# Initial credits on the staging and attention-output semaphores, with the matching wait thresholds across the SP, Pool, Activation and PE streams

A Trainium2 kernel in raw Bass, reviewed for correctness before it was run.

## The reference

~~~python
import numpy as np
import jax
import jax.numpy as jnp
def _softmax(x, axis=-1):
    return jax.nn.softmax(x, axis=axis)
def _gelu(x):
    return jax.nn.gelu(x, approximate=True)
def _silu(x):
    return jax.nn.silu(x)
def _sigmoid(x):
    return jax.nn.sigmoid(x)
def _layernorm(x, axis=-1, eps=1e-05):
    m = jnp.mean(x, axis=axis, keepdims=True)
    v = jnp.var(x, axis=axis, keepdims=True)
    return (x - m) / jnp.sqrt(v + eps)
def _scatter_add(tgt, idx, src, axis=0):
    return tgt.at[idx].add(src)
def _segment_sum(src, seg, n):
    return jax.ops.segment_sum(src, seg, n)
kernel_name = 'mk_xattn_ffn_d1_seqx_r4_b8bc81'
def setup_inputs(seed: int=0):
    np.random.seed(seed)
    _w = jnp.asarray
    def _rec_inputs():
        import jax
        import jax.numpy as jnp
        _rk = jax.random.key(seed)
        x = -0.0005207 + 1.001 * jax.random.normal(jax.random.fold_in(_rk, 1), (8, 112, 1024), jnp.float32)
        _lenS = 112 - jax.random.randint(jax.random.fold_in(_rk, 7), (8,), 0, max(1, 112 // 4) + 1, jnp.int32)
        _lenS2 = 375 - jax.random.randint(jax.random.fold_in(_rk, 8), (8,), 0, max(1, 375 // 4) + 1, jnp.int32)
        _ctx_4096P = jax.random.normal(jax.random.fold_in(_rk, 11), (8, 16, 1024), jnp.float32)
        _ctx_4096c = jax.random.dirichlet(jax.random.fold_in(_rk, 511), 0.3 * jnp.ones((16,), jnp.float32), (8, 375))
        _ctx_4096t = jnp.einsum('bsk,bkd->bsd', _ctx_4096c, _ctx_4096P)
        _ctx_4096t = _ctx_4096t * jax.lax.rsqrt(jnp.mean(jnp.square(_ctx_4096t)) + 1e-12) * 0.953939
        ctx_4096 = -0.00010331 + 0.999899 * (_ctx_4096t + 0.3 * jax.random.normal(jax.random.fold_in(_rk, 611), (8, 375, 1024), jnp.float32))
        return (x, ctx_4096)
    x, ctx_4096 = _rec_inputs()
    def _L0_xattn_setup():
        import jax, jax.numpy as jnp
        import numpy as np
        import math
        HIDDEN = 1024
        N_HEADS = 32
        HEAD_DIM = 128
        N_KV_HEADS = 4
        N_GROUPS = N_HEADS // N_KV_HEADS
        key = jax.random.key(seed)
        ks = jax.random.split(key, 6)
        B, NL, S = (8, 64, 1024)
        latents = jax.random.normal(ks[0], (B, NL, HIDDEN), dtype=jnp.float32)
        context = jax.random.normal(ks[1], (B, S, HIDDEN), dtype=jnp.float32)
        scale = 1.0 / math.sqrt(HIDDEN)
        Wq = jax.random.normal(ks[2], (HIDDEN, N_HEADS * HEAD_DIM), dtype=jnp.float32) * scale
        Wk = jax.random.normal(ks[3], (HIDDEN, N_KV_HEADS * HEAD_DIM), dtype=jnp.float32) * scale
        Wv = jax.random.normal(ks[4], (HIDDEN, N_KV_HEADS * HEAD_DIM), dtype=jnp.float32) * scale
        Wo = jax.random.normal(ks[5], (N_HEADS * HEAD_DIM, HIDDEN), dtype=jnp.float32) * scale
        return {'latents': latents, 'context': context, 'Wq': Wq, 'Wk': Wk, 'Wv': Wv, 'Wo': Wo}
    _L0_xattn_all = _L0_xattn_setup()
    _L0_xattn_in = {k: v for k, v in _L0_xattn_all.items() if k in ('Wq', 'Wk', 'Wv', 'Wo')}
    del _L0_xattn_all
    def _L0_ffn_setup():
        import jax, jax.numpy as jnp
        import numpy as np
        HID, INT, LAT, NE, K = (1024, 2048, 512, 8, 2)
        LN_EPS = 1e-05
        def _layernorm(x, gamma, beta):
            mu = jnp.mean(x, axis=-1, keepdims=True)
            var = jnp.var(x, axis=-1, keepdims=True)
            return (x - mu) * jax.lax.rsqrt(var + LN_EPS) * gamma + beta
        key = jax.random.key(seed)
        ks = jax.random.split(key, 8)
        s = lambda d: 1.0 / np.sqrt(d)
        return {'hidden_states': jax.random.normal(ks[0], (4, 512, HID), jnp.float32), 'gate_w': jax.random.normal(ks[1], (HID, NE), jnp.float32) * s(HID), 'up_w': jax.random.normal(ks[2], (HID, INT), jnp.float32) * s(HID), 'down_w': jax.random.normal(ks[3], (INT, HID), jnp.float32) * s(INT), 'fc1_w': jax.random.normal(ks[4], (HID, LAT), jnp.float32) * s(HID), 'fc2_w': jax.random.normal(ks[5], (LAT, HID), jnp.float32) * s(LAT), 'expert_w': jax.random.normal(ks[6], (LAT, LAT), jnp.float32), 'ln_gamma': jnp.ones((HID,), jnp.float32), 'ln_beta': jnp.zeros((HID,), jnp.float32)}
    _L0_ffn_all = _L0_ffn_setup()
    _L0_ffn_in = {k: v for k, v in _L0_ffn_all.items() if k in ('gate_w', 'up_w', 'down_w', 'fc1_w', 'fc2_w', 'expert_w', 'ln_gamma', 'ln_beta')}
    del _L0_ffn_all
    return {'x': x, 'ctx_4096': ctx_4096, 'L0_xattn_Wq': _L0_xattn_in['Wq'], 'L0_xattn_Wk': _L0_xattn_in['Wk'], 'L0_xattn_Wv': _L0_xattn_in['Wv'], 'L0_xattn_Wo': _L0_xattn_in['Wo'], 'L0_ffn_gate_w': _L0_ffn_in['gate_w'], 'L0_ffn_up_w': _L0_ffn_in['up_w'], 'L0_ffn_down_w': _L0_ffn_in['down_w'], 'L0_ffn_fc1_w': _L0_ffn_in['fc1_w'], 'L0_ffn_fc2_w': _L0_ffn_in['fc2_w'], 'L0_ffn_expert_w': _L0_ffn_in['expert_w'], 'L0_ffn_ln_gamma': _L0_ffn_in['ln_gamma'], 'L0_ffn_ln_beta': _L0_ffn_in['ln_beta']}
def reference(x, ctx_4096, L0_xattn_Wq, L0_xattn_Wk, L0_xattn_Wv, L0_xattn_Wo, L0_ffn_gate_w, L0_ffn_up_w, L0_ffn_down_w, L0_ffn_fc1_w, L0_ffn_fc2_w, L0_ffn_expert_w, L0_ffn_ln_gamma, L0_ffn_ln_beta):
    import jax
    import jax.numpy as jnp
    def _L0_xattn_ref(latents, context, Wq, Wk, Wv, Wo):
        import jax, jax.numpy as jnp
        import numpy as np
        import math
        HIDDEN = 1024
        N_HEADS = 32
        HEAD_DIM = 128
        N_KV_HEADS = 4
        N_GROUPS = N_HEADS // N_KV_HEADS
        b, q_len, _ = latents.shape
        kv_len = q_len + context.shape[1]
        hidden_states = jnp.concatenate([context, latents], axis=1)
        q = (latents @ Wq).reshape(b, q_len, N_KV_HEADS, N_GROUPS, HEAD_DIM)
        k = (hidden_states @ Wk).reshape(b, kv_len, N_KV_HEADS, HEAD_DIM)
        v = (hidden_states @ Wv).reshape(b, kv_len, N_KV_HEADS, HEAD_DIM)
        scale = 1.0 / math.sqrt(HEAD_DIM)
        scores = jnp.einsum('bqhgd,bkhd->bhgqk', q, k) * scale
        attn = jax.nn.softmax(scores.astype(jnp.float32), axis=-1).astype(q.dtype)
        out = jnp.einsum('bhgqk,bkhd->bqhgd', attn, v)
        out = out.reshape(b, q_len, N_HEADS * HEAD_DIM)
        return out @ Wo
    def _L0_ffn_ref(hidden_states, gate_w, up_w, down_w, fc1_w, fc2_w, expert_w, ln_gamma, ln_beta):
        import jax, jax.numpy as jnp
        import numpy as np
        HID, INT, LAT, NE, K = (1024, 2048, 512, 8, 2)
        LN_EPS = 1e-05
        def _layernorm(x, gamma, beta):
            mu = jnp.mean(x, axis=-1, keepdims=True)
            var = jnp.var(x, axis=-1, keepdims=True)
            return (x - mu) * jax.lax.rsqrt(var + LN_EPS) * gamma + beta
        logits = jnp.einsum('bsh,he->bse', hidden_states, gate_w)
        routing_weights, selected_experts = jax.lax.top_k(logits, K)
        h = jax.nn.relu(jnp.einsum('bsh,hi->bsi', hidden_states, up_w)) ** 2
        shared_out = jnp.einsum('bsi,ih->bsh', h, down_w)
        x_latent = jnp.einsum('bsh,hl->bsl', hidden_states, fc1_w)
        expert_out = jnp.einsum('bsl,lm->bsm', x_latent, expert_w)
        moe_out = expert_out * jnp.sum(routing_weights, axis=-1, keepdims=True)
        routed_out = jnp.einsum('bsl,lh->bsh', moe_out, fc2_w)
        return _layernorm(shared_out + routed_out, ln_gamma, ln_beta)
    x = x + _L0_xattn_ref(_layernorm(x, axis=-1), ctx_4096, L0_xattn_Wq, L0_xattn_Wk, L0_xattn_Wv, L0_xattn_Wo)
    x = x + _L0_ffn_ref(_layernorm(x, axis=-1), L0_ffn_gate_w, L0_ffn_up_w, L0_ffn_down_w, L0_ffn_fc1_w, L0_ffn_fc2_w, L0_ffn_expert_w, L0_ffn_ln_gamma, L0_ffn_ln_beta)
    return x
_drawn_inputs = setup_inputs
def setup_inputs(seed=0):
    import zlib
    import numpy as np
    out = dict(_drawn_inputs(seed))
    spreads = {'L0_ffn_ln_gamma': (1.0, 0.2), 'L0_ffn_ln_beta': (0.0, 0.1)}
    factors = {}
    for name, (base, spread) in spreads.items():
        noise = np.random.default_rng([zlib.crc32(name.encode()), seed]).standard_normal(out[name].shape)
        drawn = base * np.exp(spread * noise) if base else spread * noise
        out[name] = jnp.asarray(drawn.astype(out[name].dtype))
    for name, factor in factors.items():
        out[name] = (out[name] * factor).astype(out[name].dtype)
    return out
~~~

## The kernel before

This version passed the check below.

Parts that the change does not touch are left out, as marked.

~~~python
from contextlib import ExitStack
import concourse.bass as bass
from concourse import mybir
F32 = mybir.dt.float32
F32R = mybir.dt.float32r
ALU = mybir.AluOpType
ACT = mybir.ActivationFunctionType
AX = mybir.AxisListType
P = 128
B, SQ, HID = 8, 112, 1024
SC = 375
NH, NKV, D = 32, 4, 128
G = NH // NKV
INT, LAT, NE = 2048, 512, 8
KEYS = SC + SQ
KP = 488
KT = KP // 4
ROWS = B * SQ
RT = ROWS // P
HALF = ROWS // 2
NK = HID // P
QC = G * SQ
QT = QC // P
QA = 4 * P
SLAB = NK * P
SCALE = float(D) ** -0.5
EPS = 1e-5
T_Q = 0
T_WO = T_Q + NH
T_FC1 = T_WO + NKV * NK
T_EXP = T_FC1 + LAT // P
T_FC2 = T_EXP + LAT // P // 2
T_FFN = T_FC2 + HID // P // 2
N_SLABS = T_FFN + 4 * NK
C_LN1 = 0
C_Q = C_LN1 + 2 * RT
C_KV = C_Q + 2 * NH
C_WO = C_KV + 8 * B
C_LN2 = C_WO + NKV * 2 * NK
C_FC1 = C_LN2 + 4 * RT
C_GATE = C_FC1 + 2 * (LAT // P)
C_EXP = C_GATE + 5
C_FC2 = C_EXP + 2 * (LAT // P)
C_FFN = C_FC2 + 2 * NK
C_LN3 = C_FFN + 8 * NK
C_END = C_LN3 + 2 * RT
H_LN1 = 0
H_Q = H_LN1 + 2 * RT
H_KV = H_Q + 2 * NH
H_LN2 = H_KV + 8 * B
H_FC1 = H_LN2 + 2 * RT
H_EXP = H_FC1 + 2 * (LAT // P)
H_FFN = H_EXP + 2 * (LAT // P)
L_EXP = 0
L_FFN = L_EXP + 2 * (LAT // P)
LN2_GROUPS = [(what, r - (what == "n"), h) for r in range(RT + 1) for what in "yn" for h in range(2)
              if 0 <= r - (what == "n") < RT]
def xattn_ffn(nc, x, ctxT, slabs, wkv, gate, gamma, beta, out):
    with ExitStack() as top:
        def sb(name, cols, dt=F32):
            return top.enter_context(nc.sbuf_tensor(name, [P, cols], dt))
        def sem(name):
            return top.enter_context(nc.semaphore(name))
        def sems(name, n):
            return [sem(f"{name}{j}") for j in range(n)]
        def dram(name, shape):
            return nc.dram_tensor(name, shape, F32).ap()
        xt_d = dram("xt_scratch", (B, P, 2, NK, SQ))
        q_d = dram("q_scratch", (NKV * B, P, 2, G, SQ))
        k_d = dram("k_scratch", (NKV, B, P, 2 * KP))
        v_d = dram("v_scratch", (NKV, B, KT, 2, 4, D))
        k_f = k_d.rearrange("h b p c -> (h b) p c")
        v_f = v_d.rearrange("h b p l t d -> (h b) p (l t d)")
        q_f = q_d.rearrange("n p l g s -> n p (l g s)")
        x2_d = dram("x2_beta_scratch", (ROWS, HID))
        RA = sb("act_region", 2 * 2 * NK * KP, F32R)
        RB = sb("mid_region", 16384, F32R)
        RC = sb("slab_split", 4 * SLAB, F32R)
        RD = sb("small_region", 2048, F32R)
        RAW = sb("slab_raw", 2 * SLAB)
        FB = sb("tile_region", 4096)
        YR = sb("y_region", NK * ROWS)
        ident = sb("ident", P)
        ones = sb("ones", P)
        gate_raw = sb("gate_raw", NK * NE)
        small = sb("small", 224)
        def part(t, at, n):
            return t[:, at:at + n]
        XT = [part(RA, l * NK * ROWS, NK * ROWS).rearrange("p (k n) -> p k n", k=NK) for l in range(2)]
        AT = [part(RA, l * NK * ROWS, NK * ROWS).rearrange("p (b g s) -> p b g s", b=B, g=G) for l in range(2)]
        ATf = [part(RA, l * NK * ROWS, NK * ROWS).rearrange("p (b c) -> p b c", b=B) for l in range(2)]
        HT = [[part(RA, (2 * j + l) * NK * KP, NK * KP).rearrange("p (k n) -> p k n", k=NK)
               for l in range(2)] for j in range(2)]
        PIECE = 2 * 512
        WKV = [[part(RB, (2 * j + l) * PIECE, PIECE) for l in range(2)] for j in range(8)]
        QST = [[part(RB, 12 * PIECE + (2 * s + l) * ROWS, ROWS) for l in range(2)] for s in range(2)]
        PT = [part(RB, l * 4 * QC, 4 * QC).rearrange("p (t n) -> p t n", t=4) for l in range(2)]
        at = 8 * QC
        QB = [part(RB, at + s * 2 * QC, 2 * QC) for s in range(2)]
        at += 4 * QC
        KB = [part(RB, at + s * 2 * KP, 2 * KP) for s in range(2)]
        at += 4 * KP
        VB = [part(RB, at + s * 8 * D, 8 * D) for s in range(2)]
        IN = [part(RB, l * NK * ROWS, NK * ROWS).rearrange("p (k n) -> p k n", k=NK) for l in range(2)]
        WS = [[part(RC, (2 * s + l) * SLAB, SLAB) for l in range(2)] for s in range(2)]
        KVST = [[part(RD, (2 * s + l) * 512, 512) for l in range(2)] for s in range(2)]
        GT = [part(RD, l * NK * P, NK * P).rearrange("p (k n) -> p k n", k=NK) for l in range(2)]
        RAWS = [part(RAW, s * SLAB, SLAB) for s in range(2)]
        PRAW = [part(FB, s * PIECE, PIECE) for s in range(3)] * 2 + [part(YR, s * PIECE, PIECE) for s in range(2)]
        CRAW = part(FB, 0, NK * SC).rearrange("p (k n) -> p k n", k=NK)
        PR = [part(FB, i * KP, KP) for i in range(QT)]
        XIN = [part(FB, s * HID, HID) for s in range(2)]
        XN = part(FB, 2 * HID, HID)
        BETA = part(FB, 3 * HID, HID)
        RWREP = part(FB, 0, QC).rearrange("p (r n) -> p r n", r=RT)
        LGT = part(FB, ROWS, ROWS)
        RWB = part(FB, 2048, ROWS)
        RELU = part(FB, 3008, HALF)
        SQT = part(FB, 3456, HALF)
        GAMMA = part(FB, 0, HID)
        XB = [part(FB, (1 + s) * HID, HID) for s in range(2)]
        CEN = part(FB, 3 * HID, HID)
        X7 = YR[:, :].rearrange("p (r n) -> p r n", r=RT)
        Y = YR[:, :].rearrange("p (k n) -> p k n", k=NK)
        stats = small[:, 0:12]
        mv = small[:, 16:16 + 2 * RT].rearrange("p (r c) -> p r c", c=2)
        sd = small[:, 32:32 + RT]
        rs = small[:, 40:40 + RT]
        negmax = small[:, 48:48 + QT]
        rowsum = small[:, 56:56 + QT]
        rrow = small[:, 64:64 + QT]
        rw = small[:, 72:72 + RT]
        lg = small[:, 80:80 + RT * NE]
        top8 = small[:, 144:144 + RT * NE]
        bank = [top.enter_context(nc.psum_tensor(f"bank{j}", [P, 512], F32)) for j in range(8)]
        GB = [bank[7], bank[3], bank[4], bank[5]]
        SB, TB, AV = bank[0:3], bank[3:5], bank[5:7]
# ... lines 138 to 144 left out
        s_xt = sem("xt_stored")
        s_qst = sems("q_stored", 2)
        s_kvst = sems("kv_stored", 2)
        s_qk = sems("qk_loaded", 2)
        s_v = sems("v_loaded", 2)
# ... lines 150 to 177 left out
        s_pth = sem("pT_hi")
        s_ptl = sem("pT_lo")
        s_av = sem("av_done")
        s_avh = sem("av_hi")
        s_avl = sem("av_lo")
        s_zero = sem("y_zeroed")
        s_gz = sem("gate_zeroed")
# ... lines 185 to 194 left out
        def _(sp):
# ... lines 196 to 206 left out
                sp.dma_start(PRAW[j], wkv[j]).then_inc(s_piece[j % 3], 16)
            sp.wait_ge(s_ev, C_Q)
            for l in range(2):
                for b in range(B):
                    sp.dma_start(xt_d[b, :, l], f32(XT[l][:, :, b * SQ:(b + 1) * SQ])).then_inc(s_xt, 16)
            for j in range(6, 8):
                sp.dma_start(PRAW[j], wkv[j]).then_inc(s_piece[j - 3], 16)
            sp.wait_ge(s_plo, 6)
            sp.dma_start(CRAW, ctxT[0]).then_inc(s_ctx, 16)
            with sp.Fori(0, NKV) as kv:
                for g in range(G):
                    m, s = kv * G + g, g % 2
                    slab_raw(T_Q + m + 2, s, T_Q + m)
                    sp.wait_ge(s_ev, C_Q + 2 * m + 2)
                    for l in range(2):
                        sp.dma_start(q_d[bass.ds(kv * B, B), :, l, g, :].rearrange("b p s -> p b s"),
                                     f32(QST[s][l]).rearrange("p (b s) -> p b s", b=B)).then_inc(s_qst[s], 16)
            def latents(b, j):
                for l in range(2):
                    sp.dma_start(f32(HT[j][l][:, :, SC:KEYS]), xt_d[b, :, l]).then_inc(s_lat[j], 16)
            def kv_batch(b, j, more):
                if more:
                    sp.wait_ge(s_mm, C_KV + 8 * b)
                    latents(b + 1, 1 - j)
                    sp.wait_ge(s_clo, b + 1)
                    sp.dma_start(CRAW, ctxT[b + 1]).then_inc(s_ctx, 16)
                for u in range(8):
                    s = u % 2
                    sp.wait_ge(s_ev, C_KV + 8 * b + u + 1)
                    if u < 4:
                        dst, src = k_d[u, b], part(RD, s * 1024, 1024)
                        sp.dma_start(dst.rearrange("p (l c) -> p l c", l=2),
                                     f32(src).rearrange("p (l c) -> p l c", l=2)[:, :, 0:KP]).then_inc(s_kvst[s], 16)
                    else:
                        for l in range(2):
                            sp.dma_start(v_d[:, b, :, l, u - 4, :].rearrange("h p d -> p h d"),
                                         f32(KVST[s][l])[0:KT, :].rearrange("p (h d) -> p h d", h=NKV)
                                         ).then_inc(s_kvst[s], 16)
            sp.wait_ge(s_mm, C_KV)
            sp.wait_ge(s_xt, 16 * 2 * B)
            latents(0, 0)
            with sp.Fori(0, B // 2 - 1) as i:
                for j in range(2):
                    kv_batch(2 * i + j, j, True)
            kv_batch(B - 2, 0, True)
            kv_batch(B - 1, 1, False)
            def load_qk(n, s):
                sp.dma_start(f32(QB[s]), q_f[n]).then_inc(s_qk[s], 16)
                sp.dma_start(f32(KB[s]), k_f[n]).then_inc(s_qk[s], 16)
            def load_v(n, s):
                sp.dma_start(f32(VB[s])[0:KT, :], v_f[n]).then_inc(s_v[s], 16)
            sp.wait_ge(s_mm, C_WO)
            for s in range(2):
                sp.wait_ge(s_qst[s], 16 * 2 * NH // 2)
                sp.wait_ge(s_kvst[s], 16 * B * (2 + 4))
            for n in range(2):
                load_qk(n, n)
                load_v(n, n)
            def attention_loads(n, s):
                sp.wait_ge(s_s, QT * n)
                load_qk(n + 1, 1 - s)
                sp.wait_ge(s_av, 2 * n)
                load_v(n + 1, 1 - s)
            def wo_loads(kv):
                with sp.Fori(0, NK // 2) as i:
                    for s in range(2):
                        t = T_WO + kv * NK + 2 * i + s
                        slab_raw(t + 2, s, t)
            with sp.Fori(0, NKV - 1) as kv:
                with sp.Fori(0, B // 2) as i:
                    for j in range(2):
                        attention_loads(kv * B + 2 * i + j + 1, 1 - j)
                wo_loads(kv)
            with sp.Fori(0, B // 2 - 1) as i:
                for j in range(2):
                    attention_loads((NKV - 1) * B + 2 * i + j + 1, 1 - j)
            sp.wait_ge(s_t, QT * NKV * B)
            sp.dma_start(BETA, beta.partition_broadcast(P)).then_inc(s_misc, 16)
            sp.dma_start(gate_raw[:, :], gate).then_inc(s_misc, 16)
            for s in range(2):
                sp.dma_start(XIN[s], x[s * P:(s + 1) * P, :]).then_inc(s_xin[s], 16)
            wo_loads(NKV - 1)
            for r in range(RT):
                sp.wait_ge(s_x2b, r + 1)
                sp.dma_start(x2_d[r * P:(r + 1) * P, :], XIN[r % 2]).then_inc(s_x2st[r % 2], 16)
                if r + 2 < RT:
                    sp.wait_ge(s_x2st[r % 2], 16 * (r // 2 + 1))
                    sp.dma_start(XIN[r % 2], x[(r + 2) * P:(r + 3) * P, :]).then_inc(s_xin[r % 2], 16)
            with sp.Fori(0, (N_SLABS - T_FC1) // 2 - 1) as i:
                for s in range(2):
                    t = T_FC1 + 2 * i + s
                    slab_raw(t + 2, s, t)
            sp.wait_ge(s_lo, L_FFN + 4 * NK)
            for s in range(2):
                sp.wait_ge(s_x2st[s], 16 * ((RT + 1 - s) // 2))
            sp.dma_start(GAMMA, gamma.partition_broadcast(P)).then_inc(s_gamma, 16)
            for r in range(RT):
                s = r % 2
                if r >= 2:
                    sp.wait_ge(s_out[s], 16 * (r // 2))
                sp.dma_start(XB[s], x2_d[r * P:(r + 1) * P, :]).then_inc(s_xin[s], 16)
                if r >= 1:
                    sp.wait_ge(s_o, r)
                    sp.dma_start(out[(r - 1) * P:r * P, :], XB[1 - s]).then_inc(s_out[1 - s], 16)
            sp.wait_ge(s_o, RT)
            sp.dma_start(out[(RT - 1) * P:RT * P, :], XB[(RT - 1) % 2]).then_inc(s_out[(RT - 1) % 2], 16)
            for s in range(2):
                sp.wait_ge(s_out[s], 16 * ((RT + 1 - s) // 2))
        @block.gpsimd
        def _(pool):
            pool.memset(ident[:, :], 0.0).then_inc(s_const, 1)
            pool.memset(ones[:, :], 1.0).then_inc(s_const, 1)
            pool.wait_ge(s_const, 2)
            pool.affine_select(out=ident[:, :], in_=ident[:, :], compare_op=ALU.not_equal, fill=1.0, base=0,
                               pattern=[[-1, P]], channel_multiplier=1).then_inc(s_const, 1)
            def slab_lo(t, s):
                pool.wait_ge(s_whi, t + 1)
                pool.tensor_tensor(WS[s][1], RAWS[s], f32(WS[s][0]), ALU.subtract).then_inc(s_wlo, 1)
            def slabs_lo(t0, n):
                with pool.Fori(0, n // 2) as i:
                    for j in range(2):
                        slab_lo(t0 + 2 * i + j, 1 - j)
            def ctx_lo(b, j):
                pool.wait_ge(s_chi, b + 1)
                pool.tensor_tensor(HT[j][1][:, :, 0:SC], CRAW, f32(HT[j][0][:, :, 0:SC]),
                                   ALU.subtract).then_inc(s_clo, 1)
            slab_lo(0, 0)
            slabs_lo(1, NH)
            pool.wait_ge(s_mm, C_KV)
            pool.wait_ge(s_xt, 16 * 2 * B)
            for j in range(2):
                for l in range(2):
                    pool.memset(f32(HT[j][l][:, :, KEYS:KP]), 0.0).then_inc(s_pad, 1)
            with pool.Fori(0, B // 2) as i:
                for j in range(2):
                    ctx_lo(2 * i + j, j)
            pool.wait_ge(s_plo, 8)
            pool.memset(YR[:, :], 0.0).then_inc(s_zero, 1)
            pool.wait_ge(s_clo, B)
            pool.memset(FB[:, 0:QT * KP].rearrange("p (i c) -> p i c", i=QT)[:, :, KEYS:KP], 0.0).then_inc(s_zero, 1)
            for s in range(2):
                pool.wait_ge(s_kvst[s], 16 * B * (2 + 4))
            pool.memset(f32(RD[:, :]), 0.0).then_inc(s_gz, 1)
            def p_normalise(n):
                for i in range(QT):
                    pool.wait_ge(s_rec, QT * n + i + 1)
                    pool.tensor_tensor(PR[i], PR[i], rrow[:, i:i + 1].broadcast_to([P, KP]),
                                       ALU.mult).then_inc(s_pn, 1)
            p_normalise(0)
            with pool.Fori(0, NKV - 1) as kv:
                with pool.Fori(0, B) as i:
                    p_normalise(kv * B + i + 1)
                slabs_lo(T_WO + 1 + kv * NK, NK)
            with pool.Fori(0, B - 1) as i:
                p_normalise((NKV - 1) * B + i + 1)
            slabs_lo(T_WO + 1 + (NKV - 1) * NK, NK)
            pool.wait_ge(s_misc, 32)
            for r in range(RT):
                pool.wait_ge(s_xn, RT + r + 1)
                pool.tensor_tensor(XIN[r % 2], XIN[r % 2], BETA, ALU.add).then_inc(s_x2b, 1)
            slabs_lo(T_FC1 + 1, N_SLABS - T_FC1 - 2)
            slab_lo(N_SLABS - 1, 1)
        @block.scalar
        def _(act):
            def slab_hi(t, s, c):
                act.wait_ge(s_raw[s], 16 * (t // 2 + 1) if isinstance(t, int) else t[1])
                act.wait_ge(s_mm, c)
                act.activation(WS[s][0], RAWS[s], ACT.Copy).then_inc(s_whi, 1)
            def loads(t0, i):
                return (None, 16 * (t0 // 2 + 1) + 16 * i)
            def hi(c, dst, src, scale=1.0):
                act.wait_ge(s_mm, c + 1)
                act.activation(dst, src, ACT.Copy, scale=scale).then_inc(s_hi, 1)
            def sqrt_var(r, n):
                act.wait_ge(s_agg, n + 1)
                act.activation(sd[:, r:r + 1], mv[:, r, 1:2], ACT.Sqrt, bias=eps_ap).then_inc(s_sd, 1)
            def xt_hi(r, h, c):
                hi(c, XT[0][:, 4 * h:4 * h + 4, r * P:(r + 1) * P],
                   gb(c)[:, :].rearrange("p (k n) -> p k n", k=4))
            eps_ap = small[:, 208:209]
            act.wait_ge(s_link, 1)
            slab_hi(0, 0, 0)
            for r in range(RT + 1):
                if r < RT:
                    sqrt_var(r, r)
                if r >= 1:
                    for h in range(2):
                        xt_hi(r - 1, h, C_LN1 + 2 * (r - 1) + h)
            for j in range(6):
                act.wait_ge(s_piece[j % 3], 16 * (j // 3 + 1))
                act.activation(WKV[j][0], PRAW[j], ACT.Copy).then_inc(s_phi, 1)
            with act.Fori(0, NH // 2) as i:
                for s in range(2):
                    m = 2 * i + s
                    slab_hi(loads(T_Q + 2 * s, i), 1 - s, C_Q + 2 * m)
                    act.wait_ge(s_qst[s], 32 * i)
                    for h in range(2):
                        c = C_Q + 2 * s + h
                        hi(C_Q + 2 * m + h, QST[s][0][:, h * HALF:(h + 1) * HALF], gb(c)[:, 0:HALF], SCALE)
            for s in range(2):
                act.wait_ge(s_qst[s], 16 * 2 * NH // 2)
            for j in range(6, 8):
                act.wait_ge(s_piece[j - 3], 16)
                act.activation(WKV[j][0], PRAW[j], ACT.Copy).then_inc(s_phi, 1)
            def ctx_hi(b, j, c):
                act.wait_ge(s_ctx, 16 * (b + 1))
                act.wait_ge(s_mm, c)
                act.activation(HT[j][0][:, :, 0:SC], CRAW, ACT.Copy).then_inc(s_chi, 1)
            def kv_hi(b, j, before, more):
                if more:
                    ctx_hi(b + 1, 1 - j, C_KV + 8 * b)
                for u in range(8):
                    s, c = u % 2, C_KV + u
                    p, n = (P, KP) if u < 4 else (KT, 512)
                    act.wait_ge(s_kvst[s], before + [0, 0, 16, 16, 32, 32, 64, 64][u])
                    hi(C_KV + 8 * b + u, KVST[s][0][0:p, 0:n], gb(c)[0:p, 0:n])
            act.wait_ge(s_xt, 16 * 2 * B)
            ctx_hi(0, 0, C_KV)
            with act.Fori(0, B // 2 - 1) as i:
                for j in range(2):
                    kv_hi(2 * i + j, j, (2 * i + j) * 96, True)
            kv_hi(B - 2, 0, (B - 2) * 96, True)
            kv_hi(B - 1, 1, (B - 1) * 96, False)
            def exp(n, i):
                act.wait_ge(s_max, QT * n + i + 1)
                act.activation(PR[i][:, 0:KEYS], SB[i % 3][:, 0:KEYS], ACT.Exp, bias=negmax[:, i:i + 1],
                               accum_out=rowsum[:, i:i + 1]).then_inc(s_exp, 1)
            def attention(n, b, scores, av):
                for i in range(QT):
                    if av:
                        act.wait_ge(s_t, QT * (n - 1) + i + 1)
                        act.activation(PT[0][0:KT, :, i * P:(i + 1) * P],
                                       TB[i % 2][0:KT, :].rearrange("p (t n) -> p t n", t=4),
                                       ACT.Copy).then_inc(s_pth, 1)
                    if scores and i >= 1:
                        exp(n, i - 1)
                if scores:
                    exp(n, QT - 1)
                if av:
                    for a, (lo, up) in enumerate(((0, QA), (QA, QC))):
                        act.wait_ge(s_av, 2 * (n - 1) + a + 1)
                        act.activation(ATf[0][:, b, lo:up], AV[a][:, 0:up - lo], ACT.Copy).then_inc(s_avh, 1)
            def wo_slabs(kv):
                with act.Fori(0, NK // 2) as i:
                    for s in range(2):
                        slab_hi((None, 16 * (T_WO // 2 + 1 + s) + 16 * (kv * (NK // 2) + i)), 1 - s,
                                C_WO + kv * 2 * NK + 4 * i + 2 * s)
            act.wait_ge(s_zero, 2)
            attention(0, 0, True, False)
            with act.Fori(0, NKV - 1) as kv:
                with act.Fori(0, B) as b:
                    attention(kv * B + b + 1, b, True, True)
                wo_slabs(kv)
            with act.Fori(0, B - 1) as b:
                attention((NKV - 1) * B + b + 1, b, True, True)
            attention(NKV * B, B - 1, False, True)
            wo_slabs(NKV - 1)
            for g, (what, r, h) in enumerate(LN2_GROUPS):
                if what == "y" and h == 1:
                    sqrt_var(r, RT + r)
                if what == "n":
                    xt_hi(r, h, C_LN2 + g)
            def to_inner(c, j, h, dst):
                hi(c, dst[:, j, h * HALF:(h + 1) * HALF], gb(c)[:, 0:HALF])
            act.wait_ge(s_misc, 32)
            act.wait_ge(s_gz, 1)
            act.activation(GT[0][:, :, 0:NE], gate_raw[:, :].rearrange("p (k e) -> p k e", k=NK),
                           ACT.Copy).then_inc(s_phi, 1)
# ... lines 475 to 514 left out
        def _(dve):
# ... lines 516 to 535 left out
            def normalise(r, n, dst, src):
                reciprocal_sd(r, n)
                dve.tensor_scalar(dst, src, mv[:, r, 0:1], rs[:, r:r + 1], ALU.subtract, ALU.mult).then_inc(s_xn, 1)
            link(dve.memset(small[:, 208:209], EPS))
            for r in range(RT + 2):
                if r < RT:
# ... lines 542 to 552 left out
            for j in range(6):
                piece_lo(j)
            with dve.Fori(0, NH // 2) as i:
                for s in range(2):
                    for h in range(2):
# ... lines 558 to 569 left out
            def reciprocal_sum(n, i):
                dve.wait_ge(s_exp, QT * n + i + 1)
                dve.reciprocal(rrow[:, i:i + 1], rowsum[:, i:i + 1]).then_inc(s_rec, 1)
            def attention(n, b, scores, av):
                for i in range(QT):
                    if av:
                        dve.wait_ge(s_pth, QT * (n - 1) + i + 1)
                        cols = slice(i * P, (i + 1) * P)
                        dve.tensor_tensor(PT[1][0:KT, :, cols], TB[i % 2][0:KT, :].rearrange("p (t n) -> p t n", t=4),
                                          f32(PT[0][0:KT, :, cols]), ALU.subtract).then_inc(s_ptl, 1)
                    if scores:
                        dve.wait_ge(s_s, QT * n + i + 1)
                        dve.reduce_max(negmax[:, i:i + 1], SB[i % 3][:, 0:KEYS], AX.X,
                                       negate=True).then_inc(s_max, 1)
                        if i >= 2:
                            reciprocal_sum(n, i - 2)
                if scores:
                    for i in range(QT - 2, QT):
                        reciprocal_sum(n, i)
                if av:
                    for a, (first, end) in enumerate(((0, QA), (QA, QC))):
                        dve.wait_ge(s_avh, 2 * (n - 1) + a + 1)
                        dve.tensor_tensor(ATf[1][:, b, first:end], AV[a][:, 0:end - first],
                                          f32(ATf[0][:, b, first:end]), ALU.subtract).then_inc(s_avl, 1)
            def add_to_y(c, c_static, m, h):
                dve.wait_ge(s_mm, c + 1)
# ... lines 596 to 603 left out
            attention(0, 0, True, False)
            with dve.Fori(0, NKV - 1) as kv:
                with dve.Fori(0, B) as b:
                    attention(kv * B + b + 1, b, True, True)
                y_slabs(C_WO + kv * 2 * NK, C_WO)
            with dve.Fori(0, B - 1) as b:
                attention((NKV - 1) * B + b + 1, b, True, True)
# ... lines 611 to 648 left out
            for r in range(RT):
                ins = dve.max(top8[:, r * NE:(r + 1) * NE], lg[:, r * NE:(r + 1) * NE])
            link(ins)
            best = top8.rearrange("p (r e) -> p r e", e=NE)
# ... lines 653 to 673 left out
            with dve.Fori(0, 2) as f:
                with dve.Fori(0, NK // 2) as i:
                    for s in range(2):
                        for h in range(2):
# ... lines 678 to 681 left out
                            dve.scalar_tensor_tensor(out=SQT, in0=gb(C_FFN + 2 * s + h)[:, 0:HALF], scalar=0.0,
                                                     in1=RELU, op0=ALU.max, op1=ALU.mult).then_inc(s_ev, 1)
                            dve.wait_ge(s_hi, H_FFN + n + 1)
                            dve.tensor_tensor(IN[1][:, 2 * i + s, cols], SQT, f32(IN[0][:, 2 * i + s, cols]),
# ... lines 686 to 703 left out
        def _(pe):
# ... lines 705 to 716 left out
            def half_of(tiles, h):
                return lambda l, k: tiles[l][:, k, h * HALF:(h + 1) * HALF]
            def whole(b_):
                return b_[:, 0:HALF]
            def transposes(c, src):
                if c >= 4:
                    bank_free(c)
                for k in range(4):
                    last = pe.transpose(gb(c)[:, k * P:(k + 1) * P], src(k), ident[:, :])
                last.then_inc(s_mm, 1)
            pe.wait_ge(s_const, 3)
            for r in range(RT):
                pe.wait_ge(s_xn, r + 1)
                for h in range(2):
                    transposes(C_LN1 + 2 * r + h, lambda k: X7[:, r, (4 * h + k) * P:(4 * h + k + 1) * P])
            pe.wait_ge(s_ev, C_Q)
            with pe.Fori(0, NH // 2) as i:
                for s in range(2):
                    m = 2 * i + s
                    pe.wait_ge(s_wlo, T_Q + m + 1)
                    for h in range(2):
                        slab_tile(s, half_of(XT, h), whole, 0, NK, 0, C_Q + 2 * m + h, C_Q + 2 * s + h)
            pe.wait_ge(s_plo, 8)
            pe.wait_ge(s_pad, 4)
            def wkv(which, k, l, first, n):
                return WKV[which * 4 + k // 2][l][:, (k % 2) * 512 + first:(k % 2) * 512 + first + n]
            with pe.Fori(0, B // 2) as i:
                for j in range(2):
                    b = 2 * i + j
                    pe.wait_ge(s_clo, b + 1)
                    pe.wait_ge(s_lat[j], 32 * (i + 1))
                    for u in range(8):
                        bank_free(C_KV + 8 * b + u)
                        dst = gb(C_KV + u)
                        for k in range(NK):
                            if u < 4:
                                last = three(dst[:, 0:KP], [wkv(0, k, l, u * D, D) for l in range(2)],
                                             [HT[j][l][:, k, :] for l in range(2)], k == 0, k == NK - 1)
                            else:
                                last = three(dst[0:KT, :], [HT[j][l][:, k, (u - 4) * KT:(u - 3) * KT] for l in range(2)],
                                             [wkv(1, k, l, 0, 512) for l in range(2)], k == 0, k == NK - 1)
                        last.then_inc(s_mm, 1)
            def av(s, a, ts):
                first, end = ((0, QA), (QA, QC))[a]
                for t in ts:
                    last = three(AV[a][:, 0:end - first],
                                 [VB[s][0:KT, (l * 4 + t) * D:(l * 4 + t + 1) * D] for l in range(2)],
                                 [PT[l][0:KT, t, first:end] for l in range(2)], t == 0, t == 3)
                return last
            def attention(n, s, loads, scores, with_av):
                for i in range(QT):
                    if with_av:
                        pe.wait_ge(s_pn, QT * (n - 1) + i + 1)
                        pe.wait_ge(s_ptl, QT * (n - 1) + max(i - 1, 0))
                        for t in range(4):
                            last = pe.transpose(TB[i % 2][0:KT, t * P:(t + 1) * P], PR[i][:, t * KT:(t + 1) * KT],
                                                ident[:, :])
                        last.then_inc(s_t, 1)
                    if scores:
                        if i == 0:
                            pe.wait_ge(s_qk[s], loads)
                        if i >= 3 or with_av:
                            pe.wait_ge(s_exp, QT * n + max(i - 2, 0))
                        three(SB[i % 3][:, 0:KP], [QB[s][:, l * QC + i * P:l * QC + (i + 1) * P] for l in range(2)],
                              [KB[s][:, l * KP:(l + 1) * KP] for l in range(2)], True, True).then_inc(s_s, 1)
                    if with_av:
                        if i == 4:
                            pe.wait_ge(s_v[1 - s], loads_of_v(n, s))
                            pe.wait_ge(s_ptl, QT * (n - 1) + 4)
                            pe.wait_ge(s_avl, 2 * (n - 1))
                            av(1 - s, 0, [0])
                        if i == 5:
                            av(1 - s, 0, [1, 2])
                        if i == 6:
                            av(1 - s, 0, [3]).then_inc(s_av, 1)
                            pe.wait_ge(s_ptl, QT * n)
                            av(1 - s, 1, range(4)).then_inc(s_av, 1)
            def loads_of_v(n, s):
                return 8 * (n + 1) if s == 1 else 8 * n
            def loads_of_qk(n, s):
                return 16 * (n + 1) if s == 1 else 16 * (n + 2)
            def wo_slabs(kv):
                with pe.Fori(0, NK // 2) as i:
                    pe.wait_ge(s_avl, 2 * B * (kv + 1))
                    for s in range(2):
                        m = 2 * i + s
                        pe.wait_ge(s_wlo, T_WO + kv * NK + m + 1)
                        for h in range(2):
                            slab_tile(s, lambda l, k: AT[l][:, 4 * h:4 * h + 4, k, :],
                                      lambda b_: b_[:, 0:HALF].rearrange("p (b s) -> p b s", b=4),
                                      0, G, 0, C_WO + kv * 2 * NK + 2 * m + h, C_WO + 2 * s + h)
            pe.wait_ge(s_ev, C_WO)
            attention(0, 0, 32, True, False)
            with pe.Fori(0, NKV - 1) as kv:
                with pe.Fori(0, B // 2) as i:
                    pe.wait_ge(s_ev, C_WO + kv * 2 * NK)
                    for j in range(2):
                        n = kv * B + 2 * i + j + 1
                        attention(n, 1 - j, loads_of_qk(n, 1 - j), True, True)
                wo_slabs(kv)
            pe.wait_ge(s_ev, C_WO + (NKV - 1) * 2 * NK)
            with pe.Fori(0, B // 2 - 1) as i:
                for j in range(2):
                    n = (NKV - 1) * B + 2 * i + j + 1
                    attention(n, 1 - j, loads_of_qk(n, 1 - j), True, True)
            n = NKV * B - 1
            attention(n, 1, loads_of_qk(n, 1), True, True)
            attention(n + 1, 0, 0, False, True)
            wo_slabs(NKV - 1)
            pe.wait_ge(s_ev, C_LN2)
            for g, (what, r, h) in enumerate(LN2_GROUPS):
                if what == "y":
                    transposes(C_LN2 + g, lambda k: Y[:, 4 * h + k, r * P:(r + 1) * P])
                else:
                    pe.wait_ge(s_xn, RT + r + 1)
                    transposes(C_LN2 + g, lambda k: XN[:, (4 * h + k) * P:(4 * h + k + 1) * P])
            pe.wait_ge(s_ev, C_FC1)
            for m in range(LAT // P):
                pe.wait_ge(s_wlo, T_FC1 + m + 1)
                for h in range(2):
                    c = C_FC1 + 2 * m + h
                    slab_tile(m % 2, half_of(XT, h), whole, 0, NK, 0, c, c)
            pe.wait_ge(s_gs, 1)
            for h in range(2):
                c = C_GATE + h
                bank_free(c)
                for k in range(NK):
                    last = three(gb(c)[:, 0:HALF], [GT[l][:, k, :] for l in range(2)],
                                 [XT[l][:, k, h * HALF:(h + 1) * HALF] for l in range(2)], k == 0, k == NK - 1)
                last.then_inc(s_mm, 1)
            c = C_GATE + 2
            pe.wait_ge(s_ev, C_GATE + 2)
            for r in range(RT):
                last = pe.transpose(gb(c)[:, r * NE:(r + 1) * NE], LGT[0:NE, r * P:(r + 1) * P], ident[0:NE, 0:NE])
            last.then_inc(s_mm, 1)
            pe.wait_ge(s_rw, RT)
            for a, tiles in enumerate((range(0, 4), range(4, RT))):
# ... lines 854 to 886 left out
def kernel(x, ctx_4096, L0_xattn_Wq, L0_xattn_Wk, L0_xattn_Wv, L0_xattn_Wo, L0_ffn_gate_w, L0_ffn_up_w,
# ... lines 888 to 911 left out
    for name, a in laid.items():
        a = np.ascontiguousarray(a)
        arrays[f"in_{name}"] = a
        args.append(nc.dram_tensor(f"in_{name}", a.shape, mb.dt.from_np(a.dtype), kind="ExternalInput").ap())
    args.append(nc.dram_tensor("out", (ROWS, HID), mb.dt.float32, kind="ExternalOutput").ap())
# ... lines 917 to 920 left out
~~~

## The change

Staging buffers and attention-output banks start out free, so the first trip of several loops waited for a count of zero. The change makes that state explicit. Pool posts an opening credit of `FREE` on each `s_qst` and `s_kvst` semaphore and of 1 on `s_avl`, and every wait on those semaphores is raised by the same amount. The PE wait on `s_ptl` at the first two transposes of an attention step is dropped, because the previous step has already waited for that count.

~~~diff
--- before.py
+++ after.py
@@ -23,8 +23,9 @@
 QT = QC // P
 QA = 4 * P
 SLAB = NK * P
 SCALE = float(D) ** -0.5
+FREE = 16
 EPS = 1e-5
 T_Q = 0
 T_WO = T_Q + NH
 T_FC1 = T_WO + NKV * NK
@@ -256,10 +257,10 @@
             def load_v(n, s):
                 sp.dma_start(f32(VB[s])[0:KT, :], v_f[n]).then_inc(s_v[s], 16)
             sp.wait_ge(s_mm, C_WO)
             for s in range(2):
-                sp.wait_ge(s_qst[s], 16 * 2 * NH // 2)
-                sp.wait_ge(s_kvst[s], 16 * B * (2 + 4))
+                sp.wait_ge(s_qst[s], FREE + 16 * 2 * NH // 2)
+                sp.wait_ge(s_kvst[s], FREE + 16 * B * (2 + 4))
             for n in range(2):
                 load_qk(n, n)
                 load_v(n, n)
             def attention_loads(n, s):
@@ -318,8 +319,11 @@
             pool.memset(ones[:, :], 1.0).then_inc(s_const, 1)
             pool.wait_ge(s_const, 2)
             pool.affine_select(out=ident[:, :], in_=ident[:, :], compare_op=ALU.not_equal, fill=1.0, base=0,
                                pattern=[[-1, P]], channel_multiplier=1).then_inc(s_const, 1)
+            for free in (*s_qst, *s_kvst):
+                pool.memset(small[:, 212:213], 0.0).then_inc(free, FREE)
+            pool.memset(small[:, 212:213], 0.0).then_inc(s_avl, 1)
             def slab_lo(t, s):
                 pool.wait_ge(s_whi, t + 1)
                 pool.tensor_tensor(WS[s][1], RAWS[s], f32(WS[s][0]), ALU.subtract).then_inc(s_wlo, 1)
             def slabs_lo(t0, n):
@@ -344,9 +348,9 @@
             pool.memset(YR[:, :], 0.0).then_inc(s_zero, 1)
             pool.wait_ge(s_clo, B)
             pool.memset(FB[:, 0:QT * KP].rearrange("p (i c) -> p i c", i=QT)[:, :, KEYS:KP], 0.0).then_inc(s_zero, 1)
             for s in range(2):
-                pool.wait_ge(s_kvst[s], 16 * B * (2 + 4))
+                pool.wait_ge(s_kvst[s], FREE + 16 * B * (2 + 4))
             pool.memset(f32(RD[:, :]), 0.0).then_inc(s_gz, 1)
             def p_normalise(n):
                 for i in range(QT):
                     pool.wait_ge(s_rec, QT * n + i + 1)
@@ -398,14 +402,14 @@
             with act.Fori(0, NH // 2) as i:
                 for s in range(2):
                     m = 2 * i + s
                     slab_hi(loads(T_Q + 2 * s, i), 1 - s, C_Q + 2 * m)
-                    act.wait_ge(s_qst[s], 32 * i)
+                    act.wait_ge(s_qst[s], FREE + 32 * i)
                     for h in range(2):
                         c = C_Q + 2 * s + h
                         hi(C_Q + 2 * m + h, QST[s][0][:, h * HALF:(h + 1) * HALF], gb(c)[:, 0:HALF], SCALE)
             for s in range(2):
-                act.wait_ge(s_qst[s], 16 * 2 * NH // 2)
+                act.wait_ge(s_qst[s], FREE + 16 * 2 * NH // 2)
             for j in range(6, 8):
                 act.wait_ge(s_piece[j - 3], 16)
                 act.activation(WKV[j][0], PRAW[j], ACT.Copy).then_inc(s_phi, 1)
             def ctx_hi(b, j, c):
@@ -417,9 +421,9 @@
                     ctx_hi(b + 1, 1 - j, C_KV + 8 * b)
                 for u in range(8):
                     s, c = u % 2, C_KV + u
                     p, n = (P, KP) if u < 4 else (KT, 512)
-                    act.wait_ge(s_kvst[s], before + [0, 0, 16, 16, 32, 32, 64, 64][u])
+                    act.wait_ge(s_kvst[s], FREE + before + [0, 0, 16, 16, 32, 32, 64, 64][u])
                     hi(C_KV + 8 * b + u, KVST[s][0][0:p, 0:n], gb(c)[0:p, 0:n])
             act.wait_ge(s_xt, 16 * 2 * B)
             ctx_hi(0, 0, C_KV)
             with act.Fori(0, B // 2 - 1) as i:
@@ -766,9 +770,10 @@
             def attention(n, s, loads, scores, with_av):
                 for i in range(QT):
                     if with_av:
                         pe.wait_ge(s_pn, QT * (n - 1) + i + 1)
-                        pe.wait_ge(s_ptl, QT * (n - 1) + max(i - 1, 0))
+                        if i >= 2:
+                            pe.wait_ge(s_ptl, QT * (n - 1) + i - 1)
                         for t in range(4):
                             last = pe.transpose(TB[i % 2][0:KT, t * P:(t + 1) * P], PR[i][:, t * KT:(t + 1) * KT],
                                                 ident[:, :])
                         last.then_inc(s_t, 1)
@@ -782,9 +787,9 @@
                     if with_av:
                         if i == 4:
                             pe.wait_ge(s_v[1 - s], loads_of_v(n, s))
                             pe.wait_ge(s_ptl, QT * (n - 1) + 4)
-                            pe.wait_ge(s_avl, 2 * (n - 1))
+                            pe.wait_ge(s_avl, 1 + 2 * (n - 1))
                             av(1 - s, 0, [0])
                         if i == 5:
                             av(1 - s, 0, [1, 2])
                         if i == 6:
@@ -796,9 +801,9 @@
             def loads_of_qk(n, s):
                 return 16 * (n + 1) if s == 1 else 16 * (n + 2)
             def wo_slabs(kv):
                 with pe.Fori(0, NK // 2) as i:
-                    pe.wait_ge(s_avl, 2 * B * (kv + 1))
+                    pe.wait_ge(s_avl, 1 + 2 * B * (kv + 1))
                     for s in range(2):
                         m = 2 * i + s
                         pe.wait_ge(s_wlo, T_WO + kv * NK + m + 1)
                         for h in range(2):
~~~

## The check

The check is the build for the chip, then a run in the instruction-level simulator with its race detector on. The run must end, and the outputs must be finite and agree with the reference within bounds. The ways it can end:

A. it passes
B. a data race: two accesses to the same memory (SBUF, PSUM or DRAM) that nothing orders, a PSUM bank conflict among them
C. a semaphore race: a wait that different increments can meet, or an increment or clear that is not ordered with a wait and can change what the wait sees
D. deadlock or hang: instructions wait on each other for ever, whether the build finds the cycle, the simulator stops, or the run times out
E. NaN or inf turns up in an output or on the way
F. wrong values: finite, but they differ from the reference by more than the check allows
G. a read of memory that was never written or still holds another tile's data, or an access out of bounds
H. the build refuses the kernel: no space, an operand or instruction that the hardware rules do not allow, or a check of the builder such as low-precision accumulation
I. the chip stops the program with an error

## The review, before the run

**Who posts the credits.** Pool runs `pool.memset(small[:, 212:213], 0.0).then_inc(free, FREE)` four times and then once more for `s_avl`. None of these has a wait in front of it. Pool reaches them after `s_const` reaches 2, which only its own memsets feed, so the credits cannot deadlock.

**`s_qst[s]`.** Activation waits for `FREE + 32 * i`, and SP adds two DMAs of 16 per trip.
- On trip 0 the threshold is 16. The first DMA cannot supply it: SP waits on `s_ev` at `C_Q + 2 * m + 2`, and that evacuation follows the Activation write behind this wait.
- On trip 1 the threshold is 48 = 16 + 32, which needs both DMAs.
- The final total is 16 + 512 = 528. `FREE + 16 * 2 * NH // 2` is also 528, by Python precedence. SP and Activation both use it.

**`s_kvst[s]`.** Each batch adds two K stores and four V stores, 96 per slot.
- The steps `[0, 0, 16, 16, 32, 32, 64, 64]` are all shifted by 16.
- The final count is 16 + 768 = 784, which the SP and Pool waits both require.
- Pool's `RD` memset therefore still follows every store.

**`s_avl`.** Pool adds 1 and DVE adds 2 per attention step.
- At n = 1 the PE waits for 1. DVE cannot have added yet, since its increments follow PE's `av`.
- At n = 2 it waits for 3, which needs the credit and both DVE writes. No later increment can stand in, because the next ones also follow this PE wait.
- `wo_slabs` waits for 1 + 16(kv + 1), at most 65, and 64 + 1 are posted.

**Two producers on one semaphore.** In each case the first consumer wait takes in Pool's credit before the other producer can start: Pool, then Activation, DVE, SP and DMA, or Pool, then PE, Activation and DVE. No wait can be met by a different set of increments. The shown code leaves no stale threshold. In the elided DVE code a direct staging wait should be unnecessary, since `s_hi` carries that order.

**Dropped `s_ptl` wait.** For i = 0 and 1 the old threshold was QT(n−1). The preceding step executes `pe.wait_ge(s_ptl, QT * n)` at i = 6 with its own n, which is the same number. At n = 1 the old value was 0, and the banks are protected by `pe.wait_ge(s_ev, C_WO)`. For i ≥ 2 the expression is unchanged. `TB[0]` and `TB[1]` are therefore free when rewritten.

**Scratch column.** Column 212 lies outside `stats` through `top8` (which ends at 200) and outside epsilon at 208. The tensor has 224 columns. Nothing shown reads column 212.

**Least trusted place.** Five consecutive Pool memsets write the same column with no wait between them.
- They are same-engine write-after-write, over the same partitions and with the same value. The Trainium skill's GPSIMD Engine Reference gives each core a fixed set of 16 partitions, so each core meets them in order. The documented stale case is a read of another core's partitions.
- The file does guard other Pool hazards on itself, with `pool.wait_ge(s_const, 2)` and `pool.wait_ge(s_clo, B)`. A strict detector could therefore report B here.

**Increment of 16 from a compute instruction.** The Trainium skill's overview gives 1 as the compute increment, and its DMA: Bandwidth & Descriptors page asks for a dedicated semaphore that is zero at first DMA use. A builder that enforces either would refuse the code. The counts themselves remain multiples of 16, and the DMA completions only add to the value.

**Numerics, shapes and layouts.** No arithmetic, access pattern or dtype in the data path changes.

Chances: A 53%, B 24%, C 7%, D 3%, E 0.5%, F 1.5%, G 0.5%, H 9.5%, I 1%.

Forecast: A

## The result

The version failed with a data race.

~~~text
RaceCondition: Single-core race (core 0)
WRITE(small) without proper synchronization with prior op WRITE(small) which is Pool instruction #9, but this WRITE is only synchronized with Pool instructions through #6.
Prior Instruction I-826 :  PL Memset out=[dt.float32@small_set+212:[[224, 128], [1, 1]]] mode=Const constant=0  update:S[q_stored0]+=16
Current Instruction I-827 :  PL Memset out=[dt.float32@small_set+212:[[224, 128], [1, 1]]] mode=Const constant=0  update:S[q_stored1]+=16
~~~

## The repair

A later version passed the same check. Against the failing version:

~~~diff
--- before.py
+++ after.py
@@ -314,21 +314,20 @@
             for s in range(2):
                 sp.wait_ge(s_out[s], 16 * ((RT + 1 - s) // 2))
         @block.gpsimd
         def _(pool):
             pool.memset(ident[:, :], 0.0).then_inc(s_const, 1)
             pool.memset(ones[:, :], 1.0).then_inc(s_const, 1)
             pool.wait_ge(s_const, 2)
             pool.affine_select(out=ident[:, :], in_=ident[:, :], compare_op=ALU.not_equal, fill=1.0, base=0,
                                pattern=[[-1, P]], channel_multiplier=1).then_inc(s_const, 1)
-            for free in (*s_qst, *s_kvst):
-                pool.memset(small[:, 212:213], 0.0).then_inc(free, FREE)
-            pool.memset(small[:, 212:213], 0.0).then_inc(s_avl, 1)
+            for n, (free, count) in enumerate([*((q, FREE) for q in (*s_qst, *s_kvst)), (s_avl, 1)]):
+                pool.memset(small[:, 212 + n:213 + n], 0.0).then_inc(free, count)
             def slab_lo(t, s):
                 pool.wait_ge(s_whi, t + 1)
                 pool.tensor_tensor(WS[s][1], RAWS[s], f32(WS[s][0]), ALU.subtract).then_inc(s_wlo, 1)
             def slabs_lo(t0, n):
                 with pool.Fori(0, n // 2) as i:
                     for j in range(2):
                         slab_lo(t0 + 2 * i + j, 1 - j)
             def ctx_lo(b, j):
                 pool.wait_ge(s_chi, b + 1)
~~~

## Why

The fault is in the five Pool memsets that carry the opening credits:

`for free in (*s_qst, *s_kvst):`
`pool.memset(small[:, 212:213], 0.0).then_inc(free, FREE)`
`pool.memset(small[:, 212:213], 0.0).then_inc(s_avl, 1)`

All five write the same bytes, column 212 of `small` on all 128 partitions. Each raises a different semaphore when it completes, and Pool waits on none of them before the next memset. Nothing therefore states that one write has finished when the next one begins. Program order on Pool is not accepted as that statement.

The tool names the first such pair. I-826 is the memset that ends in `update:S[q_stored0]+=16`, and I-827 is the one that ends in `update:S[q_stored1]+=16`. Both have the output `small_set+212` with the pattern `[[224, 128], [1, 1]]`.

The message says that the later write is "only synchronized with Pool instructions through #6", while the earlier one is #9. The last Pool wait ahead of the memsets is `pool.wait_ge(s_const, 2)`, which covers the memsets of `ident` and `ones`. The `affine_select` after it raises `s_const` again, but Pool does not wait for that. So whatever Pool has waited for lies before the credits. How the tool numbers Pool instructions cannot be derived in full from the printed lines.

By the same reading the three following memsets, for `s_kvst[0]`, `s_kvst[1]` and `s_avl`, have the same conflict. The run stopped at the first pair, so those were not reported.

The repair turns the five into one loop and writes `small[:, 212 + n:213 + n]`. With `n` from 0 to 4 the columns are 212 to 216. They are disjoint, they lie within the 224 columns of `sb("small", 224)`, and they miss `eps_ap` at 208 and `top8`, which ends at 200. No two credits share a byte, so no order between them is needed.

That is a cure of the reported race and not a way round the checker: the conflict itself is gone, and no wait was added. The column index is the part that matters. Bringing `s_avl` into the loop with `count` gives the fifth memset its own column. The pairs of semaphore and count are the same as before.

The repair leaves everything else in the change as it was: `FREE = 16`, every raised wait on `s_qst`, `s_kvst` and `s_avl`, the guard `if i >= 2:` on `s_ptl`, and increments of 16 by a compute instruction. The repaired version passed with all of these, so none of them caused this failure or breaks this check.

The evidence does not settle whether waits between the memsets on one column would also have passed (not run).

## On a chip

Probably only the checker objects: all five memsets write 0.0 to the same place, and no line shown reads column 212. The Trainium skill's GPSIMD Engine Reference says that each Q7 core serves the same 16 partitions in every Pool instruction and starts the next one after its own share, which fits harmless repeated writes. No run on a chip is shown.

## The review in hindsight

The review found the right lines and the right letter as its main doubt: it called the five memsets the least trusted place and said that a "strict detector could therefore report B here". It still gave A 53% and B 24%.

What misled the forecast was the weight put on "They are same-engine write-after-write, over the same partitions and with the same value", followed by "so each core meets them in order". Both agree with the skill page, but they argue what the silicon would do. A forecast of A also needed the race detector to credit program order on Pool, or to forgive equal values, and nothing shown supports either. For these Pool writes the check asked whether a wait orders them.

The code already followed the stricter rule, and the review quoted it. `pool.wait_ge(s_const, 2)` stands between the memset of `ident` and the `affine_select` on the same tile, on one engine and the same partitions. `pool.wait_ge(s_clo, B)` makes Pool wait for its own increments before it overwrites `FB`. The four `s_pad` memsets run without waits between them, but each writes its own `HT[j][l]`. Against that pattern, five unwaited writes to column 212 were the exception.

Its counts of the credits were sound: the repaired version keeps them all and passes.

## What to carry to other kernels

When dummy instructions are added only to raise semaphores, list the bytes each one writes: a throwaway destination is checked for races like any other. This check refuses two Pool writes to the same bytes that no wait or explicit drain orders, even if they store the same value, so look for a wait or an explicit drain between them or for separate destinations. When a kernel already waits on an engine's own semaphores between accesses to one tile, treat that as the rule of the check and look for new code that breaks it.
